# A change to a kernel

A Trainium2 kernel in raw Bass. Each change is traced through the code before it is run; then its result is given, and at the end why.

## The inputs

From the reference program:

~~~python
kernel_name = 'mk_seq_postln_d1_jaxref_r8_7d66d2'
~~~

The reference program's inputs, by name, type and shape:

~~~text
L0_attn_x: float32 [4, 1024, 256]
L0_attn_in_proj_w: float32 [1160, 256]
L0_attn_conv_w: float32 [640, 4]
L0_attn_conv_b: float32 [640]
L0_attn_dt_bias: float32 [8]
L0_attn_A_log: float32 [8]
L0_attn_D: float32 [8]
L0_attn_ssm_norm_w: float32 [512]
L0_attn_out_proj_w: float32 [256, 512]
L0_attn_norm_mamba_w: float32 [256]
L0_attn_norm_moe_w: float32 [256]
L0_attn_gate_w: float32 [8, 256]
L0_attn_w1: float32 [8, 1024, 256]
L0_attn_w2: float32 [8, 256, 1024]
L0_attn_sp1_w: float32 [128, 256]
L0_attn_sp1_b: float32 [128]
L0_attn_sp2_w: float32 [128, 128]
L0_attn_sp2_b: float32 [128]
L0_attn_harm_w: float32 [5, 128]
L0_attn_harm_b: float32 [5]
L0_attn_unc_w: float32 [1, 128]
L0_attn_unc_b: float32 [1]
L0_attn_tox_w: float32 [1, 128]
L0_attn_tox_b: float32 [1]
L0_ffn_w_gate: int8 [256, 1024]
L0_ffn_w_up: int8 [256, 1024]
L0_ffn_w_down: int8 [1024, 256]
L0_ffn_s_gate: float32 [1024]
L0_ffn_s_up: float32 [1024]
L0_ffn_s_down: float32 [256]
~~~

## The kernel

This version passes the check below. Parts that the changes do not touch are left out, as marked.

~~~python
from contextlib import ExitStack
import concourse.bass as bass
from concourse import mybir
F32 = mybir.dt.float32
F32R = mybir.dt.float32r
I32 = mybir.dt.int32
U32 = mybir.dt.uint32
I8 = mybir.dt.int8
ALU = mybir.AluOpType
ACT = mybir.ActivationFunctionType
AX = mybir.AxisListType
P = 128
D = 256
KD = D // P
B, L = 4, 1024
T = B * L
DI = 512
KI = DI // P
NS = 64
NH = 8
HD = DI // NH
CONV = DI + 2 * NS
KC = CONV // P
TAPS = 4
PROJ = 2 * DI + 2 * NS + NH
COL_X, COL_BC, COL_DT = DI, 2 * DI, 2 * DI + 2 * NS
GT = 512
CH = GT // P
NG = T // GT
NE = 8
FF = 1024
KF = FF // P
ROWS = 256
# ... lines 34 to 44 left out
def bcast(ap, dim, n):
    ap = ap.unsqueeze(dim)
    shape = list(ap.shape)
    shape[dim] = n
    return ap.to_broadcast(shape)
def flat(ap):
    return ap.rearrange("p a b -> p (a b)")
def wait(eng, sem, value):
    if value > 0:
        eng.wait_ge(sem, value)
FFN_W = 2 * KD * FF + KF * D
MAX_ITEMS = 2 * T // ROWS + NE
NQ = CH * NG
SEQ = L // P
# ... lines 59 to 71 left out
    def __call__(self, instruction, passed=None):
# ... lines 73 to 77 left out
def inters(q):
    return q - (q + SEQ - 1) // SEQ
def keeps(q):
    return q - q // SEQ
# ... lines 82 to 85 left out
def mamba_phase(nc, io, dram, cst, routing):
    with ExitStack() as ctx:
        def sb(name, shape, dt=F32):
            return ctx.enter_context(nc.sbuf_tensor(name, shape, dt))
        def sem(name):
            return ctx.enter_context(nc.semaphore(name))
        ident, le, gt, lt, ones = cst["ident"], cst["le"], cst["gt"], cst["lt"], cst["ones"]
        half, zero1 = cst["half"], cst["zero1"]
        w_hi = sb("w_hi", [P, KD, PROJ], F32R)
        w_lo = sb("w_lo", [P, KD, PROJ], F32R)
# ... lines 96 to 100 left out
        conv_w = sb("conv_w", [P, KC, TAPS])
# ... lines 102 to 104 left out
        dt_bias = sb("dt_bias", [P, CH, NH])
        a_log = sb("a_log", [P, CH, NH])
        a_neg = sb("a_neg", [P, CH, NH])
        side = sb("side", [P, 3 * NS])
# ... lines 109 to 111 left out
        h_hi = sb("h_hi", [P, KD, GT], F32R)
        h_lo = sb("h_lo", [P, KD, GT], F32R)
        soft = sb("soft", [P, 7, CH * NH])
        dt = sb("dt", [P, 2, CH * NH])
        dt_end = sb("dt_end", [P, 2, CH * NH])
        la = sb("la", [P, CH, NH])
        pex = sb("pex", [P, 2, 2 * CH * NH + CH * NH // 2])
        la_t = sb("la_t", [P, LA_T, NH, P])
        decay = sb("decay", [P, DECAYS, NH, P])
        raw = sb("raw", [P, 2, KC, TAPS - 1 + GT])
        conv = sb("conv", [P, CONVS, GT])
# ... lines 123 to 136 stand in the diff
        h1_sq = sb("h1_sq", [P, D])
        tail_stat = sb("tail_stat", [P, 2, 8])
        h1 = sb("h1", [P, 2, D])
# ... lines 140 to 153 left out
        iota_e = sb("iota_e", [P, NE])
        base_e = sb("base_e", [P, NE])
        items_i = sb("items_i", [P, NE], I32)
# ... lines 157 to 163 stand in the diff
        xmt_ps = bank[2][:, 0:KD * P]
        state_ps, out_ps, logit_ps = bank[7][:, 0:DI // 2], bank[7][:, 0:D], bank[7][:, 0:NE]
        s = {n: sem(n) for n in (
            "weights_in", "small_in", "w_split", "w_scaled", "a_exp", "a_ready", "iota_ready", "sides_ready",
            "x_loaded0", "x_loaded1", "x_loaded2", "ss_ready", "ms_ready", "rs_ready", "xn_ready", "ht_done",
            "h_hi_ready", "h_lo_ready", "dt_done", "soft_in", "soft_exp", "soft_link", "la_ready", "cum_done",
            "pex_ready", "dtend_ready", "lat_ready", "seg_done", "decay_ready", "tile_done", "raw_ready",
            "tap_ready", "conv_link", "conv_ready", "xbc_ready", "c_moved0", "c_moved1", "halo_ready",
            "z_done", "z_ready", "s1_done", "b_ready", "cb_ready", "xdt_ready", "m_ready", "xend_ready",
            "statep_ready", "inter_done", "intra_done", "state_done", "state_ready", "yin_ready", "ytok_ready",
            "yg_ready", "yss_ready", "yt_done", "yt_ready", "out_done", "ms2_ready", "rs2_ready", "h1_ready",
            "xres_ready", "hss_ready", "ms3_ready", "rs3_ready", "xm_ready", "xmt_done", "xmt_ready",
            "logit_done", "logit_ready", "route_link", "hot_ready", "rank_done", "rank_read", "rows_ready",
            "xres_stored", "xm_sent", "counts_link")}
        block = ctx.enter_context(nc.Block())
        def tile_of(i):
            return (i + KC - 1) % KC
        @block.sync
        def _(sp):
# ... lines 183 to 185 left out
            def project(g):
                sp.wait_ge(s["xbc_ready"], KC * g + 1)
                sp.dma_start(c_low[:, g % 2], xbc[NS:2 * NS, g % 2, KC - 1, :]).then_inc(s[f"c_moved{g % 2}"], 16)
# ... lines 189 to 216 left out
        def _(pool):
# ... lines 218 to 225 left out
            def spread(g, c):
                n = CH * g + c
                pool.wait_ge(s["la_ready"], g + 1)
                wait(pool, s["seg_done"], 2 * (n - LA_T + 1))
                nc.gpsimd.tensor_tensor(la_t[:, n % LA_T], bcast(la[:, c, :], 2, P), bcast(le[:], 1, NH), ALU.mult)\
                    .then_inc(s["lat_ready"], 1)
            def decayed_state(q):
                pool.wait_ge(s["state_ready"], keeps(q))
                pool.wait_ge(s["pex_ready"], q // CH + 1)
                at = 2 * CH * NH + q % CH * NH // 2
                nc.gpsimd.tensor_tensor(state_p[:], state[:], bcast(pex[:, q // CH % 2, at:at + NH // 2], 2, HD),
                                        ALU.mult).then_inc(s["statep_ready"], 1)
# ... lines 238 to 255 left out
            for it in range(-6, NQ + 2):
                g, w = window(it)
                ahead = 0 <= g < NG
                if 0 <= it - 2:
                    h1_norm(it - 2)
                if 0 <= it < NQ and 0 < it % SEQ < SEQ - 1:
                    decayed_state(it)
# ... lines 263 to 280 stand in the diff
            pool.wait_ge(s["xm_sent"], 16 * 2 * CH * NG)
        @block.scalar
        def _(act):
            def squares(g):
                act.wait_ge(s[f"x_loaded{g % X_INS}"], 16 * (g // X_INS + 1))
                wait(act, s["ms_ready"], g)
                wait(act, s["ht_done"], KD * g)
                for c in range(CH):
                    nc.scalar.activation(x_norm[:, c], x_in[:, g % X_INS, c, :], ACT.Square,
                                         accum_out=stat[:, 0, c:c + 1]).then_inc(s["ss_ready"], 1)
            def h_parts(g):
                for k in range(KD):
                    act.wait_ge(s["ht_done"], KD * g + k + 1)
                    nc.scalar.activation(h_hi[:, k], proj_ps[1 - k][:], ACT.Copy, scale=nm_w[:, k:k + 1])\
# ... lines 295 to 300 stand in the diff
            def sums_exp(g):
                act.wait_ge(s["cum_done"], g + 1)
                nc.scalar.activation(pex[:, g % 2], cum_ps, ACT.Exp).then_inc(s["pex_ready"], 1)
            def seg_exp(g, c):
                q = CH * g + c
                wait(act, s["intra_done"], q - DECAYS + 1)
                for h in range(2):
                    act.wait_ge(s["seg_done"], 2 * q + h + 1)
                    nc.scalar.activation(flat(decay[:, q % DECAYS, 4 * h:4 * h + 4]), proj_ps[1 - h][:], ACT.Exp)\
                        .then_inc(s["decay_ready"], 1)
# ... lines 311 to 317 stand in the diff
                act.wait_ge(s["raw_ready"], n + 1)
                wait(act, s["xbc_ready"], n - CONVS + 1)
                nc.scalar.activation(conv[:, n % CONVS], raw[:, g % 2, k, TAPS - 1:], ACT.Identity,
                                     bias=conv_b[:, k:k + 1], scale=conv_w[:, k, TAPS - 1:]).then_inc(s["tap_ready"], 1)
            def conv_out(g, i):
                k, n = tile_of(i), KC * g + i
                act.wait_ge(s["conv_ready"], n + 1)
                wait(act, s["intra_done"], CH * (g - 1))
                if k == KC - 1 and g >= 2:
                    act.wait_ge(s[f"c_moved{g % 2}"], 16 * (g // 2))
                nc.scalar.activation(xbc[:, g % 2, k, :], conv[:, n % CONVS], ACT.Silu).then_inc(s["xbc_ready"], 1)
            def z_out(g, c):
# ... lines 330 to 342 stand in the diff
                act.wait_ge(s["yg_ready"], q + 1)
                wait(act, s["yss_ready"], q)
                wait(act, s["ms2_ready"], q - 1)
                nc.scalar.activation(y_sq[:], y_gated[:, q % 2], ACT.Square, accum_out=tail_stat[:, q % 2, 0:1])\
                    .then_inc(s["yss_ready"], 1)
            def yt_out(q):
                act.wait_ge(s["yt_done"], q + 1)
                wait(act, s["out_done"], q)
                nc.scalar.activation(flat(y_t[:]), yt_ps[:], ACT.Copy).then_inc(s["yt_ready"], 1)
            def h1_squares(q):
                act.wait_ge(s["h1_ready"], q + 1)
# ... lines 354 to 371 left out
            for it in range(-6, NQ + 2):
                g, w = window(it)
                ahead, scan = 0 <= g < NG, 0 <= it < NQ
                if 0 <= it - 2:
# ... lines 376 to 406 stand in the diff
                    xmt_out(it - 2)
                if scan:
                    yt_out(it)
                if 0 <= it - 1 < NQ:
                    h1_squares(it - 1)
                if w == 0:
                    if 0 <= g - 3 < NG - 1:
                        rank_out(g - 3)
# ... lines 415 to 425 stand in the diff
                    tap(g, 4)
                if ahead and w == 3:
# ... lines 428 to 431 left out
        def _(pe):
            mm = nc.tensor.matmul
            def split_mm(out, a_hi, a_lo, b_hi, b_lo, first, last):
                mm(out, a_hi, b_hi, start=first, stop=False)
                mm(out, a_hi, b_lo, start=False, stop=False)
                return mm(out, a_lo, b_hi, start=False, stop=last)
            def transposes(g):
                pe.wait_ge(s["xn_ready"], CH * (g + 1))
                for k in range(KD):
                    wait(pe, s["decay_ready"], 2 * CH * g - 1 + k)
                    for c in range(CH):
# ... lines 443 to 470 stand in the diff
                t = slice(c * P, (c + 1) * P)
                if c < 2:
                    pe.wait_ge(s["raw_ready"], KC * g + KC - 1 + c)
# ... lines 474 to 487 stand in the diff
                mm(to, side[:, NS:3 * NS], la[:, :, 0:NH // 2], start=True, stop=False)
                mm(to, side[:, 0:2 * NS], la[:, :, NH // 2:], start=False, stop=True).then_inc(s["cum_done"], 1)
            def seg(g, c):
                q = CH * g + c
# ... lines 492 to 498 stand in the diff
                        .then_inc(s["seg_done"], 1)
            def within(q):
                g, c = divmod(q, CH)
                t = slice(c * P, (c + 1) * P)
                if q % SEQ:
                    pe.wait_ge(s["state_ready"], keeps(q))
                    wait(pe, s["yin_ready"], inters(q))
                    wait(pe, s["xmt_ready"], q - 2)
                    wait(pe, s["yt_ready"], q)
                    mm(inter_ps[0], c_low[:, g % 2, t], flat(state[0:NS]), start=True, stop=True)\
# ... lines 509 to 515 stand in the diff
                    mm(intra_ps[:, k * P:(k + 1) * P], xbc[:, g % 2, k, t], d_diag[:, k], start=k == 0, stop=False)
                pe.wait_ge(s["m_ready"], q + 1)
                pe.wait_ge(s["xdt_ready"], q + 1)
                for h in range(NH):
# ... lines 520 to 535 stand in the diff
                if c == 0:
                    pe.wait_ge(s["xbc_ready"], KC * (g + 1))
                    pe.wait_ge(s[f"c_moved{g % 2}"], 16 * (g // 2 + 1))
                wait(pe, s["xdt_ready"], q)
                wait(pe, s["xend_ready"], keeps(q))
# ... lines 541 to 547 stand in the diff
            def y_transposes(q):
                pe.wait_ge(s["yg_ready"], q + 1)
                wait(pe, s["yt_ready"], q)
                wait(pe, s["yin_ready"], inters(q + 1))
                for k in range(KI):
                    i = nc.tensor.transpose(yt_ps[:, k * P:(k + 1) * P], y_gated[:, q % 2, k * P:(k + 1) * P], ident[:])
# ... lines 554 to 560 stand in the diff
                    i = mm(out_ps, y_t[:, k, :], w_out[:, k, :], start=k == 0, stop=k == KI - 1)
                i.then_inc(s["out_done"], 1)
            def xm_transposes(q):
# ... lines 564 to 566 left out
                wait(pe, s["yin_ready"], inters(min(q + 3, NQ)))
                for k in range(KD):
                    i = nc.tensor.transpose(xmt_ps[:, k * P:(k + 1) * P], xm[:, g % 2, c, k * P:(k + 1) * P], ident[:])
                i.then_inc(s["xmt_done"], 1)
# ... lines 571 to 577 stand in the diff
            def ranks(g):
                pe.wait_ge(s["hot_ready"], g + 1)
                pe.wait_ge(s["h_lo_ready"], min(KD * (g + 3) + 1, KD * NG))
                wait(pe, s["decay_ready"], min(2 * CH * (g + 3), 2 * CH * NG))
                wait(pe, s["rank_read"], g)
                mm(rank_ps[:, 0:32], lt[:], flat(hot[:, 2]), start=True, stop=True)
                mm(rank_ps[:, 32:64], ones[:], flat(hot[:, 2]), start=True, stop=True).then_inc(s["rank_done"], 1)
            for it in range(-6, NQ + 2):
                g, w = window(it)
# ... lines 587 to 610 stand in the diff
                    y_transposes(it)
                if w == 0:
# ... lines 613 to 623 stand in the diff
                if ahead and w == 3:
                    seg(g, 1)
# ... lines 626 to 630 left out
        def _(dve):
            tt, stt, ts = nc.vector.tensor_tensor, nc.vector.scalar_tensor_tensor, nc.vector.tensor_scalar
            nc.vector.memset(raw[:, 0, :, 0:TAPS - 1], 0.0).then_inc(s["halo_ready"], 1)
            nc.vector.memset(b_tok[:], 0.0)
            nc.vector.memset(side[:, 0:NS], 0.0)
            nc.vector.memset(side[:, 2 * NS:], 0.0)
            nc.vector.memset(side[:, NS:2 * NS], 1.0).then_inc(s["sides_ready"], 1)
# ... lines 638 to 641 left out
            for k in range(KI):
                ts(w_out[:, k, :], w_out[:, k, :], ssm_w[:, k:k + 1], None, ALU.mult)
                i = ts(d_diag[:, k], ident[:], d_col[:, k:k + 1], None, ALU.mult)
            for k in range(KD):
                i = ts(gate_w[:, k], gate_w[:, k], moe_w[:, k:k + 1], None, ALU.mult)
            i.then_inc(s["w_scaled"], 1)
            dve.wait_ge(s["a_exp"], 2)
            ts(a_neg[:], a_neg[:], -1.0, None, ALU.mult).then_inc(s["a_ready"], 1)
            w_stage = decay[:].rearrange("p a h t -> p (a h t)")[:, 0:KD * PROJ].rearrange("p (k n) -> p k n", k=KD)
            dve.wait_ge(s["weights_in"], 16)
            for k in range(KD):
                nc.vector.tensor_copy(w_hi[:, k], w_stage[:, k]).then_inc(s["w_split"], 1)
            for k in range(KD):
                dve.wait_ge(s["w_split"], k + 1)
                tt(w_lo[:, k], w_stage[:, k], w_hi[:, k].bitcast(F32), ALU.subtract)\
                    .then_inc(s["w_split"], 1)
# ... lines 658 to 666 left out
            def h_parts(g):
                for k in range(KD):
                    dve.wait_ge(s["h_hi_ready"], KD * g + k + 1)
                    stt(h_lo[:, k], proj_ps[1 - k][:], nm_w[:, k:k + 1], h_hi[:, k].bitcast(F32),
                        ALU.mult, ALU.subtract).then_inc(s["h_lo_ready"], 1)
            def softplus_in(g):
                link = Link(dve, s["soft_link"], SOFT_LINKS * g)
                v = soft[:, 0]
                dve.wait_ge(s["dt_done"], g + 1)
                link(tt(v, dt_ps, dt_bias[:].rearrange("p c h -> p (c h)"), ALU.add))
                stt(soft[:, 1], v, -1.0, v, ALU.mult, ALU.min).then_inc(s["soft_in"], 1)
            def softplus_out(g):
                link = Link(dve, s["soft_link"], SOFT_LINKS * g + 1)
                v, u, ln = soft[:, 0], soft[:, 2], soft[:, 3]
                p, m, d = soft[:, 4], soft[:, 5], soft[:, 6]
                dve.wait_ge(s["soft_exp"], 2 * (g + 1))
                link(ts(p, u, -0.25, 1.0 / 3, ALU.mult, ALU.add))
                link(tt(d, p, u, ALU.mult))
                link(stt(p, d, -0.5, u, ALU.add, ALU.mult))
                link(stt(d, p, 1.0, u, ALU.add, ALU.mult))
                link(tt(p, d, ln, ALU.subtract))
                link(ts(m, u, SMALL, None, ALU.is_lt))
                link(tt(d, p, m, ALU.mult))
                link(tt(p, d, ln, ALU.add))
                link(stt(dt[:, g % 2], v, 0.0, p, ALU.max, ALU.add))
                link(tt(m, dt[:, g % 2], a_neg[:].rearrange("p c h -> p (c h)"), ALU.mult))
                wait(dve, s["seg_done"], 2 * CH * g)
                ts(la[:].rearrange("p c h -> p (c h)"), m, DECAY_MIN, None, ALU.max).then_inc(s["la_ready"], 1)
                assert link.n == SOFT_LINKS - 1
            def end_weights(g):
                dve.wait_ge(s["pex_ready"], g + 1)
                wait(dve, s["xend_ready"], keeps(CH * (g - 1)))
                tt(dt_end[:, g % 2], dt[:, g % 2], pex[:, g % 2, 32:64], ALU.mult).then_inc(s["dtend_ready"], 1)
            def halo(g):
                dve.wait_ge(s["raw_ready"], KC * g)
                nc.vector.tensor_copy(raw[:, 1, :, 0:TAPS - 1], raw[:, 0, :, GT:]).then_inc(s["halo_ready"], 1)
            def convolve(g, i):
                k, n = tile_of(i), KC * g + i
                dve.wait_ge(s["tap_ready"], n + 1)
                dve.wait_ge(s["halo_ready"], (g + 1) // 2 + 1)
                link = Link(dve, s["conv_link"], (TAPS - 2) * n)
                acc = conv[:, n % CONVS, :]
                for m in range(TAPS - 1):
                    r = stt(acc, raw[:, g % 2, k, m:m + GT], conv_w[:, k, m:m + 1], acc, ALU.mult, ALU.add)
                    if m < TAPS - 2:
                        link(r)
# ... lines 713 to 722 stand in the diff
                               bcast(pex[:, g % 2, c * NH:(c + 1) * NH][:, heads], 2, HD), ALU.mult)
# ... lines 724 to 754 stand in the diff
                if q % SEQ != SEQ - 1:
                    dve.wait_ge(s["dtend_ready"], g + 1)
                    wait(dve, s["state_done"], keeps(q - 1))
                    tt(x_end[:, q % 2], x_ps[:].rearrange("p (h d) -> p h d", h=NH),
                       bcast(dt_end[:, g % 2, c * NH:(c + 1) * NH], 2, HD), ALU.mult).then_inc(s["xend_ready"], 1)
# ... lines 760 to 766 stand in the diff
                ts(tail_stat[:, q % 2, 1:2], tail_stat[:, q % 2, 0:1], 1.0 / DI, RMS_EPS, ALU.mult, ALU.add)\
                    .then_inc(s["ms2_ready"], 1)
            def residual(q):
                g, c = divmod(q, CH)
                dve.wait_ge(s["out_done"], q + 1)
                dve.wait_ge(s["rs2_ready"], q + 1)
                wait(dve, s["xm_ready"], q - 1)
                wait(dve, s["xres_ready"], q - 1)
                x = x_in[:, g % X_INS, c, :]
                stt(h1[:, q % 2], out_ps, tail_stat[:, q % 2, 2:3], x, ALU.mult, ALU.add).then_inc(s["h1_ready"], 1)
                dve.wait_ge(s["h1_ready"], q + 1)
                if c == 0:
                    wait(dve, s["xres_stored"], 16 * (g - 1))
                tt(x_res[:, g % 2, c, :], h1[:, q % 2], x, ALU.add).then_inc(s["xres_ready"], 1)
            def h1_moment(q):
                dve.wait_ge(s["hss_ready"], q + 1)
                wait(dve, s["rs3_ready"], q - 1)
                ts(tail_stat[:, q % 2, 4:5], tail_stat[:, q % 2, 3:4], 1.0 / D, RMS_EPS, ALU.mult, ALU.add)\
                    .then_inc(s["ms3_ready"], 1)
            def logit_out(q):
                g, c = divmod(q, CH)
                dve.wait_ge(s["logit_done"], q + 1)
                nc.vector.tensor_copy(logits[:, g % 2, c, :], logit_ps).then_inc(s["logit_ready"], 1)
            def route_a(g):
                link = Link(dve, s["route_link"], ROUTE_LINKS * g)
                dve.wait_ge(s["logit_ready"], CH * (g + 1))
# ... lines 793 to 800 left out
                for k in range(2):
                    r = tt(hot[:, k], bcast(iota_e[:], 1, CH), top_f[:, :, k:k + 1].to_broadcast([P, CH, NE]),
                           ALU.is_equal)
                link(r)
                tt(hot[:, 2], hot[:, 0], hot[:, 1], ALU.add).then_inc(s["hot_ready"], 1)
                link(tt(gap_all[:, CH * g:CH * (g + 1)], top[:, :, 1], top[:, :, 0], ALU.subtract))
                return link
            def route_b(g, link):
                dve.wait_ge(s["rank_read"], g + 1)
                for c in range(CH):
                    link(tt(run[:, c + 1, :], run[:, c, :], rank_in[:, 32 + c * NE:32 + (c + 1) * NE], ALU.add))
                link(tt(rank[:], run[:, 0:CH, :], rank_in[:, 0:32].rearrange("p (c e) -> p c e", c=CH), ALU.add))
                for k in range(2):
                    r = tt(picked[:, k], rank[:], hot[:, k], ALU.mult)
                link(r)
                for k in range(2):
                    r = nc.vector.tensor_reduce(row_f[:, :, k], picked[:, k], AX.X, ALU.add)
                link(r)
                wait(dve, s["xm_sent"], 16 * 2 * CH * (g - 1))
                nc.vector.tensor_copy(row_u[:, g % 2, :], flat(row_f[:])).then_inc(s["rows_ready"], 1)
                link(nc.vector.tensor_copy(rows_all[:, 2 * CH * g:2 * CH * (g + 1)], flat(row_f[:])))
                link(nc.vector.tensor_copy(run[:, 0, :], run[:, CH, :]))
                assert link.n == ROUTE_LINKS, link.n
            links = {}
            for it in range(-6, NQ + 3):
                g, w = window(it)
                ahead, scan = 0 <= g < NG, 0 <= it < NQ
                if 0 <= it - 3:
                    logit_out(it - 3)
                if 0 <= it - 2 < NQ:
                    h1_moment(it - 2)
# ... lines 832 to 863 stand in the diff
                    if ahead:
                        end_weights(g)
            link = route_a(NG - 1)
            route_b(NG - 1, link)
            table = routing["table"]
            link = Link(dve, s["counts_link"], 1)
            row = slice(0, 1)
# ... lines 871 to 873 left out
            link(tt(n_rows, end, base_e[:], ALU.subtract))
            link(ts(n_rows, n_rows, float(ROWS - 1), None, ALU.add))
# ... lines 876 to 879 left out
            link(ts(routing["step"][:], n_items, float(ROWS), float(-REGION), ALU.mult, ALU.add))
            for e in range(NE):
                link(tt(before[:, e:e + 1], n_items[:, e:e + 1], before[:, e - 1:e] if e else zero1[:],
                        ALU.add))
            link(nc.vector.tensor_copy(table[:, FIRST + 1:FIRST + 1 + NE], before[row, :]))
def expert_phase(nc, io, dram, cst, routing):
    with ExitStack() as ctx:
        def sb(name, shape, dt=F32):
            return ctx.enter_context(nc.sbuf_tensor("e_" + name, shape, dt))
        def sem(name):
            return ctx.enter_context(nc.semaphore("e_" + name))
# ... lines 891 to 893 left out
        w_hi = sb("w_hi", [P, 2, W1 + W2], F32R)
        w_lo = sb("w_lo", [P, 2, W1 + W2], F32R)
# ... lines 896 to 899 left out
        h_hi = sb("h_hi", [P, KF, ROWS], F32R)
        h_lo = sb("h_lo", [P, KF, ROWS], F32R)
# ... lines 902 to 907 left out
        bank = [ctx.enter_context(nc.psum_tensor(f"e_bank{i}", [P, 512], F32)) for i in range(7)]
# ... lines 909 to 943 left out
        def _(pool):
            passed = Pass(pool, s["pool_passed"])
            nc.gpsimd.memset(zeros[:], 0.0).then_inc(s["zeros_ready"], 1)
            def split(e, par):
                pool.wait_ge(s["w_in"], 16 * (e + 1))
                passed()
                for n in range(2):
                    t = slice(n * half_w, (n + 1) * half_w)
                    nc.gpsimd.tensor_copy(w_hi[:, par, t], stage[:, t]).then_inc(s["w_split"], 1)
                    pool.wait_ge(s["w_split"], 2 * e + n + 1)
# ... lines 954 to 976 left out
        def _(act):
# ... lines 978 to 986 left out
            for n in range(2):
                t = slice(n * half_w, (n + 1) * half_w)
                nc.scalar.activation(w_hi[:, 0, t], stage[:, t], ACT.Copy).then_inc(s["w_split"], 1)
# ... lines 990 to 1021 left out
        def _(pe):
# ... lines 1023 to 1026 left out
            mm = nc.tensor.matmul
# ... lines 1028 to 1035 left out
            def body(e, par, items, first):
# ... lines 1037 to 1042 left out
                with pe.Fori(0, items) as g:
                    i = first + g
                    pe.wait_ge(s["x_lo_ready"], KD * (i + 1))
                    for p in range(pairs):
                        pe.wait_ge(s["h_lo_ready"], pairs * i + 1)
# ... lines 1048 to 1059 left out
                    for r, p in order:
                        pe.wait_ge(s["h_lo_ready"], pairs * i + p + 2)
# ... lines 1062 to 1071 left out
        def _(dve):
            tt, stt, ts = nc.vector.tensor_tensor, nc.vector.scalar_tensor_tensor, nc.vector.tensor_scalar
            dve.sem_inc(s["h_lo_ready"], 1)
# ... lines 1075 to 1083 left out
            tt(routing["back_rows"][:], rows[:], shift[:], ALU.add).then_inc(s["ffn_ready"], 1)
            for n in range(2):
                t = slice(n * half_w, (n + 1) * half_w)
                dve.wait_ge(s["w_split"], n + 1)
                tt(w_lo[:, 0, t], stage[:, t], w_hi[:, 0, t].bitcast(F32), ALU.subtract).then_inc(s["w_ready"], 1)
            def x_parts(i):
                dve.wait_ge(s["x_hi_ready"], KD * (i + 1))
                for k in range(KD):
                    stt(x_lo[:, k], xt_ps[:, k * ROWS:(k + 1) * ROWS], moe_w[:, k:k + 1], x_hi[:, k].bitcast(F32),
                        ALU.mult, ALU.subtract).then_inc(s["x_lo_ready"], 1)
# ... lines 1094 to 1096 left out
            def body(e, par, items, first):
                with dve.Fori(0, items) as g:
                    i = first + g
                    dve.wait_ge(s["y_done"], i + 1)
                    for p in range(pairs):
# ... lines 1102 to 1104 left out
                        tt(flat(h_lo[:, 2 * p:2 * p + 2]), h_ps[p][:],
                           flat(h_hi[:, 2 * p:2 * p + 2]).bitcast(F32), ALU.subtract).then_inc(s["h_lo_ready"], 1)
# ... lines 1107 to 1110 left out
def ffn_phase(nc, io, dram, cst, routing, out):
    with ExitStack() as ctx:
        def sb(name, shape, dt=F32):
            return ctx.enter_context(nc.sbuf_tensor("f_" + name, shape, dt))
        def sem(name):
            return ctx.enter_context(nc.semaphore("f_" + name))
# ... lines 1117 to 1140 left out
        bank = [ctx.enter_context(nc.psum_tensor(f"f_bank{i}", [P, 512], F32)) for i in range(8)]
# ... lines 1142 to 1241 left out
        def _(pe):
            mm = nc.tensor.matmul
# ... lines 1244 to 1290 left out
        def _(dve):
            tt, stt, ts = nc.vector.tensor_tensor, nc.vector.scalar_tensor_tensor, nc.vector.tensor_scalar
# ... lines 1293 to 1313 left out
            def moments(g, n, to, tile, stated, aggregated, done):
# ... lines 1315 to 1319 left out
                ts(tile[:, 0], to[:, :, 1], LN_EPS, None, ALU.add).then_inc(s[done], 1)
            def shift(g, to, tile, ready, done):
                dve.wait_ge(s[ready], g + 1)
                stt(tile[:, 2], to[:, :, 0], -1.0, tile[:, 1], ALU.mult, ALU.mult).then_inc(s[done], 1)
# ... lines 1324 to 1331 left out
            def scale_down(g, n):
# ... lines 1333 to 1335 left out
                tt(y[:, g % 2, 2 * n:2 * n + 2], down_ps[n][:].rearrange("p (c d) -> p c d", c=2),
                   bcast(s_down[:], 1, 2), ALU.mult).then_inc(s["y_scaled"], 1)
            def add_x1(g):
                dve.wait_ge(s["y_scaled"], 2 * g + 2)
                tt(y[:, g % 2], y[:, g % 2], x1[:, g % X1_BUFS], ALU.add).then_inc(s["y_ready"], 1)
# ... lines 1341 to 1404 left out
def build(nc, io, out):
# ... lines 1406 to 1410 left out
    with ExitStack() as ctx:
        def sb(name, shape, dt=F32):
            return ctx.enter_context(nc.sbuf_tensor(name, shape, dt))
# ... lines 1414 to 1425 left out
        cst["started"] = ctx.enter_context(nc.semaphore("constants_ready"))
# ... lines 1427 to 1484 left out
~~~

## The check

Each version is built for the chip and then run in the instruction-level simulator with its race detector on. The run must end, and the outputs must be finite and agree with the reference within bounds. A version can fail by a data race, a semaphore race, a deadlock, NaN or inf, wrong values, a read of memory that it has not written, or a refusal by the build. The simulator fills memory that was never written with NaN and refuses most reads of bytes that still belong to an earlier tile.

## Change 1, to the kernel above

~~~diff
--- before.py
+++ after.py
@@ -123,14 +123,12 @@
         xbc = sb("xbc", [P, 2, KC, GT])
         c_low = sb("c_low", [NS, 2, GT])
         z_act = sb("z_act", [P, 2, CH, DI])
-        cb = sb("cb", [P, P])
         b_tok = sb("b_tok", [P, 2, 3 * NS])
         x_dt = sb("x_dt", [P, 2, NH, HD])
         x_end = sb("x_end", [P, 2, NH, HD])
         state = sb("state", [P, NH // 2, HD])
         state_p = sb("state_p", [P, NH // 2, HD])
         y_in = sb("y_in", [P, NH, HD])
-        y_tok = sb("y_tok", [P, DI])
         y_gated = sb("y_gated", [P, 2, DI])
         y_t = sb("y_t", [P, KI, P])
         y_sq = sb("y_sq", [P, DI])
@@ -157,7 +155,7 @@
         rows_all, gap_all = routing["rows"], routing["gap"]
         bank = [ctx.enter_context(nc.psum_tensor(f"bank{i}", [P, 512], F32)) for i in range(8)]
         proj_ps = bank[0:2]
-        dt_ps, cum_ps, rank_ps = bank[0][:, 0:32], bank[0][:, 0:80], bank[1][:, 0:64]
+        dt_ps, cum_ps, rank_ps = bank[3][:, 0:32], bank[3][:, 0:80], bank[1][:, 0:64]
         inter_ps = bank[2][:, D:2 * D], bank[6][:, 0:D]
         intra_ps, x_ps, yt_ps = bank[3], bank[4], bank[6]
         cb_ps, bt_ps = bank[5][:, 0:P], bank[5][:, P:P + NS]
@@ -263,18 +261,18 @@
                 if w == 2:
                     if 0 <= g - 3:
                         send(g - 3, (0, 1))
+                if w == 3:
                     if ahead:
                         spread(g, 0)
                         spread(g, 1)
-                if w == 3:
                     if 0 <= g + 1 < NG:
                         norm(g + 1)
-                    if ahead:
-                        spread(g, 2)
                 if w == 0 and 0 <= g - 1 < NG:
                     spread(g - 1, 3)
                 if 0 <= it < NQ:
                     y_norm(it)
+                if ahead and w == 3:
+                    spread(g, 2)
                 if w == 2 and 0 <= g - 3:
                     send(g - 3, (2, 3))
             send(NG - 1, (0, 1, 2, 3))
@@ -295,6 +293,7 @@
                         .then_inc(s["h_hi_ready"], 1)
             def softplus(g):
                 act.wait_ge(s["soft_in"], g + 1)
+                nc.scalar.preload_act_table_set("natural_log_exp_and_others")
                 nc.scalar.activation(soft[:, 2], soft[:, 1], ACT.Exp).then_inc(s["soft_exp"], 1)
                 act.wait_ge(s["soft_exp"], 2 * g + 1)
                 nc.scalar.activation(soft[:, 3], soft[:, 2], ACT.Ln, bias=1.0).then_inc(s["soft_exp"], 1)
@@ -311,7 +310,7 @@
             def raw_out(g, i):
                 act.wait_ge(s["tile_done"], KC * g + i + 1)
                 wait(act, s["conv_ready"], KC * (g - 1))
-                nc.scalar.activation(raw[:, g % 2, tile_of(i), TAPS - 1:], proj_ps[(i + 1) % 2][:], ACT.Identity)\
+                nc.scalar.activation(raw[:, g % 2, tile_of(i), TAPS - 1:], proj_ps[i % 2][:], ACT.Identity)\
                     .then_inc(s["raw_ready"], 1)
             def tap(g, i):
                 k, n = tile_of(i), KC * g + i
@@ -330,13 +329,13 @@
                 q = CH * g + c
                 act.wait_ge(s["z_done"], q + 1)
                 wait(act, s["yg_ready"], q - 2 * CH + 1)
-                nc.scalar.activation(z_act[:, g % 2, c, :], proj_ps[c % 2][:], ACT.Silu).then_inc(s["z_ready"], 1)
+                nc.scalar.activation(z_act[:, g % 2, c, :], proj_ps[1 - c % 2][:], ACT.Silu).then_inc(s["z_ready"], 1)
             def rank_out(g):
                 act.wait_ge(s["rank_done"], g + 1)
                 wait(act, s["rows_ready"], g)
                 nc.scalar.activation(rank_in[:], rank_ps, ACT.Copy).then_inc(s["rank_read"], 1)
             def b_out(q):
-                act.wait_ge(s["cb_ready"], q + 1)
+                act.wait_ge(s["m_ready"], q + 1)
                 wait(act, s["state_done"], keeps(q - 1))
                 nc.scalar.activation(b_tok[:, q % 2, NS:2 * NS], bt_ps, ACT.Copy).then_inc(s["b_ready"], 1)
             def y_squares(q):
@@ -376,31 +375,34 @@
                     normalize(it - 2)
                 if ahead and w == 2:
                     conv_out(g, 1)
+                    softplus(g)
+                if w == 3 and 0 <= g + 1 < NG:
+                    squares(g + 1)
+                if scan:
+                    y_squares(it)
+                if ahead and w == 1:
+                    conv_out(g, 0)
+                if ahead and w == 2:
+                    conv_out(g, 2)
                     tap(g, 3)
                 if ahead and w == 3:
                     conv_out(g, 3)
-                if scan:
-                    y_squares(it)
+                    conv_out(g, 4)
                 if 0 <= it + 1 < NQ and (it + 1) % SEQ != SEQ - 1:
                     b_out(it + 1)
-                if w == 3 and 0 <= g + 1 < NG:
-                    squares(g + 1)
                 if w == 0:
                     if 0 <= g - 1 < NG:
                         seg_exp(g - 1, 3)
                     if ahead:
                         h_parts(g)
                 if ahead and w == 1:
-                    conv_out(g, 0)
-                    raw_out(g, 1)
                     raw_out(g, 2)
-                    tap(g, 1)
+                    raw_out(g, 3)
+                    tap(g, 2)
                 if ahead and w == 2:
-                    conv_out(g, 2)
                     z_out(g, 0)
                     z_out(g, 1)
                 if ahead and w == 3:
-                    conv_out(g, 4)
                     sums_exp(g)
                     seg_exp(g, 0)
                 if 0 <= it - 2:
@@ -415,11 +417,10 @@
                     if ahead:
                         raw_out(g, 0)
                         tap(g, 0)
+                        raw_out(g, 1)
+                        tap(g, 1)
                 if ahead and w == 1:
-                    raw_out(g, 3)
                     raw_out(g, 4)
-                    tap(g, 2)
-                    softplus(g)
                 if ahead and w == 2:
                     z_out(g, 2)
                     z_out(g, 3)
@@ -443,28 +444,28 @@
                         i = nc.tensor.transpose(proj_ps[1 - k][:, c * P:(c + 1) * P],
                                                 x_norm[:, c, k * P:(k + 1) * P], ident[:])
                     i.then_inc(s["ht_done"], 1)
-            def dt_proj(g):
-                if g == 0:
-                    pe.wait_ge(s["w_split"], 4)
-                pe.wait_ge(s["h_lo_ready"], KD * (g + 1))
-                for c in range(CH):
-                    for k in range(KD):
-                        t = slice(c * P, (c + 1) * P)
-                        i = split_mm(dt_ps[:, c * NH:(c + 1) * NH], h_hi[:, k, t], h_lo[:, k, t],
-                                     w_hi[:, k, COL_DT:], w_lo[:, k, COL_DT:], k == 0, k == KD - 1)
-                i.then_inc(s["dt_done"], 1)
+            def dt_proj(g, c):
+                if c == 0:
+                    wait(pe, s["yg_ready"], CH * g - 3)
+                t = slice(c * P, (c + 1) * P)
+                for k in range(KD):
+                    i = split_mm(dt_ps[:, c * NH:(c + 1) * NH], h_hi[:, k, t], h_lo[:, k, t],
+                                 w_hi[:, k, COL_DT:], w_lo[:, k, COL_DT:], k == 0, k == KD - 1)
+                if c == CH - 1:
+                    i.then_inc(s["dt_done"], 1)
             def tile(g, i):
                 n = KC * g + i
                 if i == 0:
+                    if g == 0:
+                        pe.wait_ge(s["w_split"], 4)
                     pe.wait_ge(s["h_lo_ready"], KD * (g + 1))
+                elif i == 1:
                     wait(pe, s["rank_read"], g - 2)
-                elif i == 1:
-                    pe.wait_ge(s["soft_in"], g + 1)
                 else:
                     pe.wait_ge(s["raw_ready"], n - 1)
                 col = COL_BC if i == 0 else COL_X + (i - 1) * P
                 for k in range(KD):
-                    r = split_mm(proj_ps[(i + 1) % 2][:], w_hi[:, k, col:col + P], w_lo[:, k, col:col + P],
+                    r = split_mm(proj_ps[i % 2][:], w_hi[:, k, col:col + P], w_lo[:, k, col:col + P],
                                  h_hi[:, k, :], h_lo[:, k, :], k == 0, k == KD - 1)
                 r.then_inc(s["tile_done"], 1)
             def z_tile(g, c):
@@ -474,14 +475,14 @@
                 else:
                     pe.wait_ge(s["z_ready"], CH * g + c - 1)
                 for k in range(KD):
-                    r = split_mm(proj_ps[c % 2][:], h_hi[:, k, t], h_lo[:, k, t],
+                    r = split_mm(proj_ps[1 - c % 2][:], h_hi[:, k, t], h_lo[:, k, t],
                                  w_hi[:, k, 0:DI], w_lo[:, k, 0:DI], k == 0, k == KD - 1)
                 r.then_inc(s["z_done"], 1)
             def sums(g):
                 if g == 0:
                     pe.wait_ge(s["sides_ready"], 1)
                 pe.wait_ge(s["la_ready"], g + 1)
-                pe.wait_ge(s["z_ready"], CH * g + 3)
+                wait(pe, s["yg_ready"], CH * g - 1)
                 for n, m in enumerate((le, gt)):
                     mm(cum_ps[:, 32 * n:32 * n + 32], m[:], la[:].rearrange("p c h -> p (c h)"), start=True, stop=True)
                 to = cum_ps[:, 64:80].rearrange("p (c h) -> p c h", c=CH)
@@ -492,7 +493,7 @@
                 pe.wait_ge(s["lat_ready"], q + 1)
                 for h in range(2):
                     if c == 0:
-                        pe.wait_ge(*((s["pex_ready"], g + 1) if h else (s["z_ready"], CH * (g + 1))))
+                        pe.wait_ge(s["z_ready"], CH * g + 3 + h)
                     else:
                         pe.wait_ge(s["decay_ready"], 2 * q + h - 1)
                     mm(proj_ps[1 - h][:], gt[:], flat(la_t[:, q % LA_T])[:, h * GT:(h + 1) * GT], start=True, stop=True)\
@@ -509,7 +510,9 @@
                         .then_inc(s["inter_done"], 1)
                     mm(inter_ps[1], xbc[NS:2 * NS, g % 2, KC - 1, t], flat(state[NS:2 * NS]),
                        start=True, stop=True).then_inc(s["inter_done"], 1)
-                wait(pe, s["ytok_ready"], q)
+                wait(pe, s["yg_ready"], q)
+                wait(pe, s["soft_in"], min((q + 6) // CH, NG))
+                wait(pe, s["pex_ready"], min((q + 4) // CH, NG))
                 if q == 0:
                     pe.wait_ge(s["w_scaled"], 1)
                 for k in range(KI):
@@ -520,16 +523,14 @@
                     i = mm(intra_ps[:, h * HD:(h + 1) * HD], decay[:, q % DECAYS, h, :], x_dt[:, q % 2, h, :],
                            start=False, stop=h == NH - 1)
                 i.then_inc(s["intra_done"], 1)
-                if q % SEQ != SEQ - 1:
-                    pe.wait_ge(s["xend_ready"], keeps(q + 1))
-                    pe.wait_ge(s["b_ready"], keeps(q + 1))
-                    wait(pe, s["state_ready"], keeps(q))
-                    wait(pe, s["h1_ready"], q - 1)
-                    wait(pe, s["logit_ready"], q - 2)
-                    xe = flat(x_end[:, q % 2])
-                    mm(state_ps, b_tok[:, q % 2, NS:3 * NS], xe[:, 0:DI // 2], start=True, stop=False)
-                    mm(state_ps, b_tok[:, q % 2, 0:2 * NS], xe[:, DI // 2:], start=False, stop=True)\
-                        .then_inc(s["state_done"], 1)
+            def hand_on(q):
+                pe.wait_ge(s["xend_ready"], keeps(q + 1))
+                pe.wait_ge(s["b_ready"], keeps(q + 1))
+                wait(pe, s["h1_ready"], q)
+                xe = flat(x_end[:, q % 2])
+                mm(state_ps, b_tok[:, q % 2, NS:3 * NS], xe[:, 0:DI // 2], start=True, stop=False)
+                mm(state_ps, b_tok[:, q % 2, 0:2 * NS], xe[:, DI // 2:], start=False, stop=True)\
+                    .then_inc(s["state_done"], 1)
             def front(q):
                 g, c = divmod(q, CH)
                 t = slice(c * P, (c + 1) * P)
@@ -541,7 +542,7 @@
                 for k in range(KI):
                     nc.tensor.transpose(x_ps[:, k * P:(k + 1) * P], xbc[:, g % 2, k, t], ident[:])
                 wait(pe, s["b_ready"], keeps(q))
-                wait(pe, s["cb_ready"], q)
+                wait(pe, s["m_ready"], q)
                 nc.tensor.transpose(bt_ps, xbc[0:NS, g % 2, KC - 1, t], ident[0:NS, 0:NS])
                 mm(cb_ps, xbc[0:NS, g % 2, KC - 1, t], c_low[:, g % 2, t], start=True, stop=True)\
                     .then_inc(s["s1_done"], 1)
@@ -554,7 +555,7 @@
                 i.then_inc(s["yt_done"], 1)
             def out_proj(q):
                 pe.wait_ge(s["yt_ready"], q + 1)
-                pe.wait_ge(s["state_ready"], keeps(min(q + 2, NQ)))
+                wait(pe, s["state_ready"], keeps(q + 1))
                 wait(pe, s["h1_ready"], q)
                 wait(pe, s["logit_ready"], q - 1)
                 for k in range(KI):
@@ -571,7 +572,7 @@
             def gate_logits(q):
                 pe.wait_ge(s["xmt_ready"], q + 1)
                 wait(pe, s["logit_ready"], q)
-                pe.wait_ge(s["h1_ready"], min(q + 2, NQ))
+                pe.wait_ge(s["state_ready"], keeps(min(q + 3, NQ)))
                 for k in range(KD):
                     i = mm(logit_ps, xm_t[:, k * P:(k + 1) * P], gate_w[:, k], start=k == 0, stop=k == KD - 1)
                 i.then_inc(s["logit_done"], 1)
@@ -587,24 +588,28 @@
                 ahead, scan = 0 <= g < NG, 0 <= it < NQ
                 if scan:
                     within(it)
+                if 0 <= it - 1 < NQ:
+                    out_proj(it - 1)
                 if 0 <= it + 1 < NQ:
                     front(it + 1)
-                if 0 <= it - 1 < NQ:
-                    out_proj(it - 1)
                 if w == 0:
                     if 0 <= g - 1 < NG:
                         seg(g - 1, 3)
                     if ahead:
                         transposes(g)
                 if ahead and w == 1:
-                    tile(g, 1)
                     tile(g, 2)
+                    dt_proj(g, 0)
+                    tile(g, 3)
+                    dt_proj(g, 1)
                 if ahead and w == 2:
                     z_tile(g, 0)
                     z_tile(g, 1)
                 if ahead and w == 3:
                     sums(g)
                     seg(g, 0)
+                if scan and it % SEQ != SEQ - 1:
+                    hand_on(it)
                 if 0 <= it - 2:
                     xm_transposes(it - 2)
                 if scan:
@@ -613,11 +618,12 @@
                     if 0 <= g - 3 < NG - 1:
                         ranks(g - 3)
                     if ahead:
-                        dt_proj(g)
                         tile(g, 0)
+                        tile(g, 1)
                 if ahead and w == 1:
-                    tile(g, 3)
+                    dt_proj(g, 2)
                     tile(g, 4)
+                    dt_proj(g, 3)
                 if ahead and w == 2:
                     z_tile(g, 2)
                     z_tile(g, 3)
@@ -713,10 +719,9 @@
                 r.then_inc(s["conv_ready"], 1)
             def middle(q):
                 g, c = divmod(q, CH)
-                added = intra_ps[:]
                 if q % SEQ:
                     dve.wait_ge(s["inter_done"], 2 * inters(q + 1))
-                    wait(dve, s["ytok_ready"], q)
+                    wait(dve, s["ytok_ready"], inters(q))
                     for n in range(2):
                         heads = slice(n * NH // 2, (n + 1) * NH // 2)
                         i = tt(y_in[:, heads], inter_ps[n].rearrange("p (h d) -> p h d", h=NH // 2),
@@ -724,31 +729,26 @@
                     i.then_inc(s["yin_ready"], 1)
                     dve.wait_ge(s["yin_ready"], inters(q + 1))
                     dve.wait_ge(s["intra_done"], q + 1)
-                    wait(dve, s["yg_ready"], q)
-                    tt(y_tok[:], flat(y_in[:]), intra_ps[:], ALU.add).then_inc(s["ytok_ready"], 1)
+                    tt(intra_ps[:], flat(y_in[:]), intra_ps[:], ALU.add).then_inc(s["ytok_ready"], 1)
+                    dve.wait_ge(s["ytok_ready"], inters(q + 1))
                 else:
                     dve.wait_ge(s["intra_done"], q + 1)
-                    wait(dve, s["yg_ready"], q)
-                    nc.vector.tensor_copy(y_tok[:], intra_ps[:]).then_inc(s["ytok_ready"], 1)
-                dve.wait_ge(s["ytok_ready"], q + 1)
                 dve.wait_ge(s["z_ready"], q + 1)
                 wait(dve, s["yt_done"], q - 1)
                 wait(dve, s["yss_ready"], q - 1)
-                tt(y_gated[:, q % 2], y_tok[:], z_act[:, g % 2, c, :], ALU.mult).then_inc(s["yg_ready"], 1)
-                if q % SEQ == SEQ - 1:
-                    return
+                tt(y_gated[:, q % 2], intra_ps[:], z_act[:, g % 2, c, :], ALU.mult).then_inc(s["yg_ready"], 1)
+            def hand_on(q):
                 dve.wait_ge(s["state_done"], keeps(q + 1))
+                wait(dve, s["inter_done"], 2 * inters(q + 1))
                 if q % SEQ:
                     dve.wait_ge(s["statep_ready"], mids(q + 1))
                     tt(flat(state[:]), flat(state_p[:]), state_ps, ALU.add).then_inc(s["state_ready"], 1)
                 else:
-                    wait(dve, s["inter_done"], 2 * inters(q))
                     nc.vector.tensor_copy(flat(state[:]), state_ps).then_inc(s["state_ready"], 1)
             def front(q):
                 g, c = divmod(q, CH)
                 dve.wait_ge(s["s1_done"], q + 1)
-                wait(dve, s["m_ready"], q)
-                tt(cb[:], cb_ps, le[:], ALU.mult).then_inc(s["cb_ready"], 1)
+                tt(cb_ps, cb_ps, le[:], ALU.mult).then_inc(s["cb_ready"], 1)
                 wait(dve, s["intra_done"], q - 1)
                 tt(x_dt[:, q % 2], x_ps[:].rearrange("p (h d) -> p h d", h=NH),
                    bcast(dt[:, g % 2, c * NH:(c + 1) * NH], 2, HD), ALU.mult).then_inc(s["xdt_ready"], 1)
@@ -760,7 +760,7 @@
                 dve.wait_ge(s["decay_ready"], 2 * q + 2)
                 dve.wait_ge(s["cb_ready"], q + 1)
                 m = decay[:, q % DECAYS]
-                tt(m, m, bcast(cb[:], 1, NH), ALU.mult).then_inc(s["m_ready"], 1)
+                tt(m, m, bcast(cb_ps, 1, NH), ALU.mult).then_inc(s["m_ready"], 1)
             def y_moment(q):
                 dve.wait_ge(s["yss_ready"], q + 1)
                 wait(dve, s["rs2_ready"], q - 1)
@@ -832,32 +832,33 @@
                 if w == 0 and 0 <= g - 3 < NG - 1:
                     links[g - 3] = route_a(g - 3)
                 if ahead and w == 1:
-                    softplus_in(g)
                     if g % 2:
                         halo(g)
                     convolve(g, 0)
                 if ahead and w == 2:
-                    softplus_out(g)
+                    softplus_in(g)
                     convolve(g, 2)
                 if ahead and w == 3:
+                    convolve(g, 3)
                     convolve(g, 4)
                 if scan:
                     middle(it)
+                if 0 <= it - 1 < NQ:
+                    residual(it - 1)
                 if 0 <= it + 1 < NQ:
                     front(it + 1)
                 if scan:
                     y_moment(it)
-                if 0 <= it - 1 < NQ:
-                    residual(it - 1)
                 if ahead and w == 0:
                     h_parts(g)
-                if w == 1:
-                    if ahead:
-                        convolve(g, 1)
-                    if 0 <= g - 3 < NG - 1:
-                        route_b(g - 3, links[g - 3])
+                if ahead and w == 1:
+                    convolve(g, 1)
+                if scan and it % SEQ != SEQ - 1:
+                    hand_on(it)
+                if w == 1 and 0 <= g - 3 < NG - 1:
+                    route_b(g - 3, links[g - 3])
                 if ahead and w == 2:
-                    convolve(g, 3)
+                    softplus_out(g)
                 if w == 3:
                     if 0 <= g + 1 < NG:
                         norm(g + 1)
~~~

### Trace

1. Hunks in order.
- Buffers `cb` and `y_tok` are removed.
- `dt_ps` and `cum_ps` move from bank 0 to bank 3, which is `intra_ps`.
- Pool moves its `spread` calls to w 3.
- ACT gains `preload_act_table_set`, uses `proj_ps[i % 2]` and `proj_ps[1 - c % 2]`, makes `b_out` wait on `m_ready`, and gets a new loop order.
- PE splits `dt_proj` into four pieces, gives `tile`, `sums` and `seg` new waits, gives `within` waits on `yg_ready`, `soft_in` and `pex_ready`, and moves the state matmuls to `hand_on`.
- DVE works in place in `intra_ps` and `cb_ps`, splits off `hand_on`, and moves `softplus_in` to w 2 and `softplus_out` late in w 2.

2. Which iteration is (g, w)? The body of `window` is left out, so printed uses must fix it.
- The loop starts at it = -6, and `norm(g + 1)` at w 3 admits g = -1.
- DVE `end_weights(g)` stands at the end of a w 3 iteration. `front(4g)`, called earlier in iteration 4g-1, waits `dtend_ready` g+1. So w 3 is no later than 4g-2.
- The new `sums(g)` waits `yg_ready` 4g-1, which is `middle(4g-2)`, so w 3 is no earlier than 4g-2. Any earlier and PE would wait for a gate whose own `within` it has yet to issue.
- Both bounds give w 3 at 4g-2, w 2 at 4g-3, w 1 at 4g-4 and w 0 at 4g-5. The start -6 is then g = -1, w = 3, which fits.

3. Operands of the in-place operations. `tt(intra_ps[:], flat(y_in[:]), intra_ps[:])` has one PSUM input and fp32 output. `tt(cb_ps, cb_ps, le[:])`, the mask product and the gate product also have one PSUM input each. The PSUM page of the Trainium skill forbids a VectorE instruction two tensor inputs from PSUM. The operands are legal, and the `ytok_ready` and `cb_ready` waits cover same-engine read after write.

4. `cb_ps` lifetime. PE `front(q)` waits `m_ready` q before rewriting bank 5, and `m_ready` q is the last reader of the previous mask. `b_out(q)` reads bank 5 only after `m_ready` q+1, so it does not meet DVE there. The next `front` waits `b_ready` keeps(q+1). This bank is ordered.

5. Tile parity. At w 0, tile 0 goes to bank 0 and tile 1 to bank 1. Tile 0 waits for both h_lo parts, and tile 1 adds `rank_read` g-2 for bank 1. Tiles 2, 3 and 4 wait `raw_ready` n-1, the reader of their bank. Tile 4 ends in bank 0, so z 0 takes bank 1 after raw 3 and z 1 takes bank 0 after raw 4. `seg(g,0)` half 0 takes bank 1, last read by z 2, with `z_ready` 4g+3. Half 1 takes bank 0 with 4g+4. These close.

6. Does `dt_proj` collide with the gate reading bank 3? For g = 1, w 1 is it = 0. PE has issued `within(0)`, then `dt_proj(1,0)` waits `yg_ready` 1, which is `middle(0)`. The bank is free then, and pieces 1 to 3 follow in PE order. The entry side closes.

7. Does the next user of bank 3 wait until `dt_ps` has been read? The reader is `tt(v, dt_ps, dt_bias...)` in `softplus_in(1)`, issued by DVE at w 2, it = 1. It waits `dt_done` 2, raised by `dt_proj(1,3)` at the end of PE iteration 0. The following `tt` there increments `soft_in` to 2.
- PE then runs `within(1)`. Its guard is `wait(pe, s["soft_in"], min((q + 6) // CH, NG))`, which is 7 // 4 = 1. Group 0 already raised that value in iteration -3.
- The value that would cover group 1 is 2, and it is first demanded at q = 2. A middle trip gives the same: g = 4, `dt_proj` at it = 12, `within(13)` waits 19 // 4 = 4, while 5 is the covering count. In general q = 4g-3 gives (4g+3) // 4 = g.

8. Could another wait in `within(1)` order it?
- `state_ready` keeps(1) = 1 comes from DVE `hand_on(0)` in iteration 0, before `softplus_in(1)` in iteration 1.
- `yin_ready` inters(1) = 0 is no wait.
- `xmt_ready` is asked for -1.
- `yt_ready` 1 is ACT's iteration 0, and ACT `softplus(1)` is in iteration 1.
- `yg_ready` 1 is `middle(0)`, also earlier on DVE.
- `pex_ready` is 5 // 4 = 1, group 0.
- `m_ready` 2 comes from `front(1)` in DVE iteration 0, and stands after the diagonal matmuls anyway.

None reaches DVE iteration 1 before the matmul `intra_ps[:, k*P:(k+1)*P]` with `start=k == 0`. That matmul writes columns 0 to 127, over `dt_ps` columns 0 to 31. PE writes bank 3 while DVE may be reading it or has yet to. The skill's PSUM page says such a pair on one bank and quadrant must be guarded by a semaphore, since the chip does not arbitrate. The finding is an unordered read and write.

9. The same question for `cum_ps`. `sums(1)` runs at it = 2, and `within(3)` waits `pex_ready` 7 // 4 = 1, one short as well. Here `yt_ready` 3 comes from ACT `yt_out(2)`, which ACT issues after `sums_exp(1)`. The PSUM page calls the ScalarE queue strict FIFO, so the read precedes the signal. Since q = 4g-1 is never a multiple of 8, the `yt_ready` wait in the `q % SEQ` branch is always taken. It closes indirectly, unlike the soft case, where the reader lies in the same iteration as the writer.

10. State hand-over. `hand_on(0)` on PE waits `xend_ready`, `b_ready` and `h1_ready` 0. DVE waits `state_done` 1 and `inter_done` before it rewrites `state`. For bank 7, `out_proj(q)` waits `state_ready` keeps(q+1), and `gate_logits` waits keeps(q+3) for the state written one iteration on. PE order puts `hand_on(it)` before the logits of it-2 and after `out_proj(it-1)`, whose reader is waited through `h1_ready` it. No cycle appears.

11. Cycle check at w 1, it = 0. `middle(0)` needs `intra_done` 1 and `z_ready` 1, both earlier work, so the `dt_proj` wait is met. ACT's `conv_out(1,0)` stands after `y_squares(0)`, and tile 2 needs only `raw_ready` of tile 0 from w 0. At w 2, ACT `softplus` needs `soft_in`, whose inputs do not depend on later ACT work. Nothing hangs.

12. Preload. `preload_act_table_set("natural_log_exp_and_others")` names a set that the ScalarE page lists with both exp and ln. Whether the builder accepts the call is not printed, and no refusal follows from these lines.

13. Weighing. The `soft_in` threshold one group short in `within(4g-3)` is the fault met first, at q = 1, and the lack of order holds on every schedule. If PE runs ahead, dt values would also be wrong, but the race detector should report the bank 3 conflict first. A builder refusal over the preload is a small remaining possibility. The forecast is a data race on bank 3.

Verdict before the run: it fails with a data race (chance of passing: 12 in 100).

### Result

The version failed with a data race.

~~~text
PsumBankConflict: PSUM bank conflict (core 0): DVE READ(bank3) and the earlier PE WRITE(bank3) both use PSUM bank 3, partitions 0-31, and nothing orders them: the earlier instruction is PE instruction #200 and engine DVE is only synchronized with PE instructions through #190.
Prior Instruction I-2277 :  PE Matmult out=[dt.float32@bank3_set+192:[[512, 128], [1, 64]]] in=[dt.float32@x_dt_set+704:[[1024, 128], [1, 64]], dt.float32@decay_set+1408:[[6144, 128], [1, 128]]] start_tensor_calc=False stop_tensor_calc=False tile_size=(128, 128) tile_position=(0, 0) 
Current Instruction I-5196 : DVE TensorTensor wait:S[dt_done]>=2 out=[dt.float32@soft_set:[[224, 128], [1, 32]]] in=[dt.float32@bank3_set:[[512, 128], [1, 32]], dt.float32@dt_bias_set:[[32, 128], [1, 32]]] op=AluOpType.add  update:S[soft_link]++1
~~~

## Trying a fix

Step 7 found it: PE #200 is head 3 of `within(1)`; the DVE read waiting `dt_done` 2 is `softplus_in(1)`. The `soft_in` guard needs `q + 7`, and step 9's `pex_ready` guard `q + 5`. `gate_logits` likewise lost the `h1_ready` wait that covers `residual(30)` and `residual(31)`.

~~~diff
--- before.py
+++ after.py
@@ -512,6 +512,6 @@
                        start=True, stop=True).then_inc(s["inter_done"], 1)
                 wait(pe, s["yg_ready"], q)
-                wait(pe, s["soft_in"], min((q + 6) // CH, NG))
-                wait(pe, s["pex_ready"], min((q + 4) // CH, NG))
+                wait(pe, s["soft_in"], min((q + 7) // CH, NG))
+                wait(pe, s["pex_ready"], min((q + 5) // CH, NG))
                 if q == 0:
                     pe.wait_ge(s["w_scaled"], 1)
@@ -574,4 +574,5 @@
                 wait(pe, s["logit_ready"], q)
                 pe.wait_ge(s["state_ready"], keeps(min(q + 3, NQ)))
+                pe.wait_ge(s["h1_ready"], min(q + 2, NQ))
                 for k in range(KD):
                     i = mm(logit_ps, xm_t[:, k * P:(k + 1) * P], gate_w[:, k], start=k == 0, stop=k == KD - 1)
~~~

At q = 4g-3 the `soft_in` count becomes g+1, and at q = 4g-1 the `pex_ready` count does. Both readers depend only on PE work issued earlier, so no cycle appears. The `h1_ready` wait asks for the residual of the output projection just issued, which DVE reaches without later PE work. The risk left is a second conflict in the reordered loops that the first one hid, perhaps resting on a left-out line. Chance of passing: 82 in 100.

The patched version passed the check.

The patched version passed in the simulator; it was not run on a chip. The run confirms that the change's layout holds, and the `soft_in` hunk cures the reported fault. The text before the patch says that the `pex_ready` guard needs `q + 5`; it does not, since the `yt_ready` wait of step 9 already orders that read, so this hunk is redundant. The `h1_ready` hunk mends the tail, but no run tested it alone. No part of the change is given up but the removal of the `h1_ready` wait from `gate_logits`.

## Why change 1 failed

Two engines on one PSUM bank and quadrant need ordering, whatever the columns; the rule is the PSUM page's, and the message applies it. Before the change `dt_ps` lay in bank 0, and `tile(g, 1)`, its next writer, waited for `soft_in` g + 1.

A chip is exposed too. If the two accesses overlap, its PSUM raises `PSUM_COLLISION` without stalling and colliding readers mostly get wrong data. The first diagonal matmul also overwrites columns 0 to 127, which include `dt_ps`.

The trace in hindsight. The forecast was right. Step 7 decided it and step 8 excluded the other waits.

Step 10 is false where it says "whose reader is waited through `h1_ready` it". `hand_on` is skipped at it = 7, 15, 23 and 31. At the first three, `xmt_ready` still covers the reader: ACT issues `b_out(it + 1)` before `xmt_out(it - 2)`, and `b_out` waits for a mask that DVE makes after `residual(it - 1)`. At it = 31 there is no such `b_out`. There `gate_logits(29)` waits `state_ready` keeps(32) = 28, and its `xmt_ready` and `logit_ready` waits do not reach `residual(30)`, the reader of `out_ps` in bank 7, which raises `h1_ready` to 31. `gate_logits(30)` at it = 32 lacks the wait for `residual(31)` in the same way. The removed `min(q + 2, NQ)` gave exactly 31 and 32. This is a likely second fault, which no run showed; the call of `gate_logits` and part of `xm_transposes` stand in left-out lines. The patched version has the wait back.

Step 10 also says "the state written one iteration on"; keeps(q+3) counts through `hand_on(q+2)`, the same iteration as `gate_logits(q)`.

Step 7 names a `tt` as the instruction that raises `soft_in`; it is the `stt` after it, which does not change the argument.

Step 12's builder doubt is settled, since the version reached simulation. Step 2 inferred the left-out `window`. Step 1 is too broad on Pool: only `spread(g, 0)` and `spread(g, 1)` move to w 3; `spread(g, 2)` was there already and now follows `y_norm`, and `spread(g - 1, 3)` stays at w 0.

To carry over. When a buffer moves into a PSUM bank that another engine's loop reuses, compute the reuse guard at the first iteration after the new write and check that its value exceeds the one the previous group left, or that another wait already orders the read, as `yt_ready` does for `cum_ps`. When a wait is replaced by one inside a conditional block, repeat the check for the iterations that skip the block.
